# A change to a kernel

A Trainium2 kernel in raw Bass. Each change is traced through the code before it is run; then its result is given, and at the end why.

## The inputs

From the reference program:

~~~python
kernel_name = 'mk_gnn_resnorm_d2_gnn_r64_6af5fe'
~~~

The reference program's inputs, by name, type and shape:

~~~text
x: float32 [512, 128]
src: int32 [16896]
dst: int32 [16896]
edge_type_3: int32 [16896]
edge_weight: float32 [16896]
L0_gnn_conv1_wih: float32 [512, 128]
L0_gnn_conv1_whh: float32 [512, 128]
L0_gnn_conv1_bih: float32 [512]
L0_gnn_conv1_bhh: float32 [512]
L0_gnn_conv1_wl: float32 [128, 128]
L0_gnn_conv1_bl: float32 [128]
L0_gnn_conv1_wr: float32 [128, 128]
L0_gnn_conv2_wih: float32 [512, 128]
L0_gnn_conv2_whh: float32 [512, 128]
L0_gnn_conv2_bih: float32 [512]
L0_gnn_conv2_bhh: float32 [512]
L0_gnn_conv2_wl: float32 [128, 128]
L0_gnn_conv2_bl: float32 [128]
L0_gnn_conv2_wr: float32 [128, 128]
L1_gnn_weight: float32 [3, 128, 128]
~~~

## The kernel

This version passes the check below. Parts that the changes do not touch are left out, as marked.

~~~python
from contextlib import ExitStack
import numpy as np
import concourse.bass as bass
from concourse import mybir
F32 = mybir.dt.float32
F16 = mybir.dt.float16
I32 = mybir.dt.int32
ACT = mybir.ActivationFunctionType
ALU = mybir.AluOpType
P = 128
H_SCALE = 2.0 ** 8
W_SCALE = 2.0 ** 7
G_SCALE = H_SCALE * W_SCALE
X_SCALE = 2.0 ** 4
WX_SCALE = G_SCALE / X_SCALE
EPS = 1e-5
LO = 32
WARM = 6
DIRECT = (1, 3, 12)
BY_ONEHOT = (0,) + DIRECT
GATE_I, GATE_F, GATE_G, GATE_O = range(4)
BANKS = ((GATE_I, GATE_F), (GATE_G, GATE_O))
def build_program(nc, x, src, rel, turned_x, direct_rows, step_columns, src_cols, rel_cols, dst_cols, norm_cols,
                  bias_columns, bias_rows, turned_wih, turned_whh, turned_lin, bl, rgcn_w, out):
    N, C = x.shape
    E = src.shape[0]
    T = E // N
    NR = rgcn_w.shape[0]
    K = N // P
    G = 4 * C
    HN = N // 2
    XS = len(BY_ONEHOT)
    DEEP = 5
    SLOTS = DEEP * K
    fetched = [(l, t) for l in range(2) for t in range(1, T) if t not in DIRECT]
    TILES = E // P
    NM = 12
    GR = NM // 2
    BLOCKS = TILES // NM + 1
    SIZES = (GR,) + (NM,) * (BLOCKS - 2) + (TILES - GR - NM * (BLOCKS - 2),)
    ENDS = ((0, GR),) + ((0, GR, NM),) * (BLOCKS - 2) + ((0, 4, 6),)
    PE_TILES = (6, 5, 4, 5, 4, 5, 4, 5, 4, 5, 4, 3)
    NPE, NG = max(PE_TILES), max(size - by_pe for size, by_pe in zip(SIZES, PE_TILES))
    FIRST = tuple(sum(SIZES[:c]) for c in range(BLOCKS))
    PE_FIRST = tuple(sum(PE_TILES[:c]) for c in range(BLOCKS + 1))
    PT = PE_FIRST[BLOCKS]
    GT = TILES - PT
    PICK_BLOCKS = (0, 5, 9, BLOCKS)
    PICK_PIECES = (3, 4, 1)
    AHEAD = 4
    assert C == P and len(PE_TILES) == BLOCKS and N == G and NM <= SLOTS
    gate_table = [nc.dram_tensor(f"gate_table{l}", (N, G), F32, kind="Internal").ap() for l in range(2)]
    msg_table = nc.dram_tensor("msg_table", (N, NR * C), F32, kind="Internal").ap()
    msg_rows = msg_table.rearrange("n (r c) -> (n r) c", c=C)
    code_table = nc.dram_tensor("code_table", (PT, P), F16, kind="Internal").ap()
    with ExitStack() as ctx:
        early, recurrent_only = ctx.enter_context(ExitStack()), ctx.enter_context(ExitStack())
        def sb_early(name, shape, dt):
            return early.enter_context(nc.sbuf_tensor(name, shape, dt))
        def sb_recurrent(name, shape, dt):
            return recurrent_only.enter_context(nc.sbuf_tensor(name, shape, dt))
        def sb(name, shape, dt):
            return ctx.enter_context(nc.sbuf_tensor(name, shape, dt))
        def sem(name):
            return ctx.enter_context(nc.semaphore(name))
        def pair(name):
            return [sem(f"{name}_{h}") for h in range(2)]
        gates = ctx.enter_context(nc.psum_tensor("gates", [P, 2, 2, 2 * HN], F32))
        work = ctx.enter_context(nc.psum_tensor("work", [P, 4, 512], F32))
        gate_bank = [gates[:, b // 2, b % 2, :] for b in range(4)]
        table_bank = [[gate_bank[2], gate_bank[3], work[:, 2, :], work[:, 3, :]],
                      [gate_bank[0], gate_bank[1], gate_bank[2], work[:, 2, :]]]
        src_bank = [gate_bank[0], gate_bank[1], work[:, 2, :], work[:, 3, :]]
        sage_bank = [work[:, 2, 0:HN], work[:, 1, 0:HN]]
        x_bank = [gate_bank[3][:, 0:HN], work[:, 3, 0:HN]]
        sum_bank = [work[:, b, 0:HN] for b in (3, 2)]
        turned_bank = [work[:, b, 0:HN] for b in (1, 0)]
        whhT = [sb_early(f"whhT{l}", [P, G], F32) for l in range(2)]
        lin_in = sb_early("lin_in", [P, 4, C], F32)
        src_direct = sb_early("src_direct", [XS, N], I32)
        bias_in = sb_early("bias_in", [2, 2, G], F32)
        src_rows16 = sb_early("src_rows16", [XS, N], F16)
        row_pick = sb_early("row_pick", [XS, XS], F16)
        src_direct16 = sb_early("src_direct16", [P, XS, N], F16)
        early.close()
        pick_onehot = [sb("pick_onehot0", [P, K, PE_FIRST[PICK_BLOCKS[1]] * P], F16)]
        msg_hi = sb("msg_hi", [P, AHEAD, GR, C], F16)
        wih_hi = [sb_recurrent(f"wih_hi{l}", [P, G], F16) for l in (1, 0)][::-1]
        wih_lo = [sb_recurrent(f"wih_lo{l}", [P, G], F16) for l in range(2)]
        src_onehot = sb_recurrent("src_onehot", [P, XS, K, N], F16)
        x_hi = sb_recurrent("x_hi", [P, K, C], F16)
        x_lo = sb_recurrent("x_lo", [P, K, C], F16)
        xg_hi = sb_recurrent("xg_hi", [P, 2, N], F16)
        xg_lo = sb_recurrent("xg_lo", [P, 2, N], F16)
        act_g = sb_recurrent("act_g", [P, 2, HN], F32)
# ... lines 96 to 115 left out
        bias_cols = sb("bias_cols", [P, 2, 4], F32)
# ... lines 117 to 139 left out
        block_iota = sb("block_iota", [P, K], F32)
# ... lines 141 to 189 left out
        src_taken = sem("src_taken")
        onehot_built = sem("onehot_built")
# ... lines 192 to 197 left out
        xg_hi_ready = sem("xg_hi_ready")
        xg_lo_ready = sem("xg_lo_ready")
# ... lines 200 to 206 left out
        rows_in = [sem(f"rows_in{s}") for s in range(SLOTS)]
# ... lines 208 to 253 left out
        def tiles_of(c):
            return [(True, n) for n in range(PE_TILES[c])] + [(False, n) for n in range(SIZES[c] - PE_TILES[c])]
        def pool_first(c):
            return FIRST[c] - PE_FIRST[c]
        def edge_column(c, m):
            by_pe, n = tiles_of(c)[m]
            column = PE_FIRST[c] + n if by_pe else PT + pool_first(c) + n
            return slice(column, column + 1)
        def slot_fills(c, n):
            return sum(SIZES[b] - PE_TILES[b] > n for b in range(c % 2, c + 1, 2))
        def pick_region(c):
            region = sum(c >= b for b in PICK_BLOCKS[1:])
            return region, PE_FIRST[c] - PE_FIRST[PICK_BLOCKS[region]]
        def pick_parts(c):
            half = (PE_TILES[c] + 1) // 2
            return (0, half), (half, PE_TILES[c])
        product_bank = [gate_bank[0], gate_bank[1], work[:, 0, :], work[:, 2, :], work[:, 3, :], gate_bank[2]]
        def relation(n, r):
            return product_bank[n][:, r * C:(r + 1) * C]
        def groups():
            return [(k, *group) for k, group in enumerate((c, first, end) for c, ends in enumerate(ENDS)
                                                          for first, end in zip(ends, ends[1:]))]
        def steps_done(l, t):
            return l * T + t + 1
        def store_half(engine, h):
            engine.wait_ge(result_ready, 2 * (h + 1))
            engine.dma_start(out[h * HN:(h + 1) * HN, :].rearrange("(k p) c -> p k c", p=P),
                             result[:, 2 * h:2 * (h + 1), :]).then_inc(result_stored, 16)
# ... lines 282 to 284 left out
            def store_chunk(l, k):
                sp.wait_ge(table_taken[k % 2], l * (K // 2) + k // 2 + 1)
                sp.dma_start(gate_table[l][k * P:(k + 1) * P, :], table_sb[:, k, :]).then_inc(table_stored, 16)
# ... lines 288 to 322 left out
        def _(pool):
# ... lines 324 to 329 left out
            pool.wait_ge(iota_ready, 2)
            pool.tensor_copy(block_iota[:, :], block_iota_i[:, :]).then_inc(iota_ready, 1)
            pool.memset(eps_col[:, :], EPS).then_inc(eps_ready, 1)
            pool.wait_ge(src_loaded, 16)
            for turn, (l, t) in enumerate(fetched):
                j = turn % DEEP
                if turn == 0 or fetched[turn - 1][0] != l:
                    pool.wait_ge(table_stored, 16 * K * (l + 1))
                if turn >= DEEP:
                    pool.wait_ge(gates1[1], steps_done(*fetched[turn - DEEP]))
                for k in range(K):
                    pool.indirect_dma_start(
                        rows[:, j * K + k, :], None, gate_table[l],
                        bass.IndirectOffsetOnAxis(src_steps[:, t, k:k + 1], axis=0)
                        ).then_inc(rows_in[j * K + k], 16)
            pool.wait_ge(edge_ready, 2)
            pool.wait_ge(msg_stored, 16 * K)
            for c in range(BLOCKS):
                for n in range(SIZES[c] - PE_TILES[c]):
                    if c >= 3:
                        pool.wait_ge(rows_taken, pool_first(c - 2) + min(n + 1, SIZES[c - 2] - PE_TILES[c - 2]))
                    pool.indirect_dma_start(
                        edge_rows[:, c % 2, n, :], None, msg_rows,
                        bass.IndirectOffsetOnAxis(msg_index[:, pool_first(c) + n:pool_first(c) + n + 1], axis=0)
                        ).then_inc(edge_rows_in[c % 2][n], 16)
        @block.scalar
        def _(act):
# ... lines 357 to 359 left out
            act.preload_act_table(ACT.Sigmoid)
            def high_of_wih(l):
                act.wait_ge(wih_loaded[l], 16)
                act.activation(wih_hi[l][:, :], wihT[l][:, :], ACT.Copy, scale=WX_SCALE).then_inc(wih_hi_ready, 1)
            def high_of_x(half, nodes):
                act.activation(x_hi[:, half, :].rearrange("p k c -> p (k c)"), nodes, ACT.Copy, scale=X_SCALE
                               ).then_inc(x_hi_ready, 1)
            def take_x(l, e):
                act.wait_ge(x_gathered[0], l * XS + e + 1)
                act.activation(xg_hi[:, e % 2, :], work[:, 0, :], ACT.Copy).then_inc(xg_hi_ready, 1)
            def table_part(l, k):
                act.wait_ge(projected, l * K + k + 1)
                act.activation(table_sb[:, k, :], table_bank[l][k], ACT.Copy, scale=G_SCALE).then_inc(table_taken[k % 2], 1)
            def take_src(e):
                act.wait_ge(src_spread, e + 1)
                act.activation(src_direct16[:, e, :], src_bank[e], ACT.Copy).then_inc(src_taken, 1)
            take_src(0)
            high_of_wih(0)
            take_src(1)
            act.wait_ge(nodes_loaded, 16)
            high_of_x(slice(0, K), x_nodes[:, :, :].rearrange("p k c -> p (k c)"))
            table_part(0, 0)
            table_part(0, 2)
            act.wait_ge(whh_loaded[0], 16)
            act.activation(whh_hi[0][:, :], whhT[0][:, :], ACT.Copy, scale=W_SCALE).then_inc(whh_hi_ready, 1)
            take_x(0, 0)
            take_src(2)
            def tanh_of_cell(h, counted):
                act.wait_ge(c_ready[h], counted)
                act.activation(tanh_c[:, h, :], cell[:, h, :], ACT.Tanh).then_inc(tanh_ready[h], 1)
            def high_of_h(h, counted):
                act.wait_ge(h_full_ready[h], counted)
                act.activation(h_hi[:, h, :], h_full[:, h, :], ACT.Copy).then_inc(h_hi_ready[h], 1)
            def gates_i_f(h, counted):
                act.wait_ge(gates0[h], counted)
                act.activation(act_if[:, h, :], gates[:, h, 0, :], ACT.Sigmoid, scale=1 / G_SCALE).then_inc(if_ready[h], 1)
            def biased_i_f(l, h, counted, wanted):
                act.wait_ge(gates0[h], counted)
                for gate in wanted:
                    ins = act.activation(act_if[:, h, gate * HN:(gate + 1) * HN], gates[:, h, 0, gate * HN:(gate + 1) * HN],
                                         ACT.Sigmoid, scale=1 / G_SCALE, bias=bias_cols[:, l, gate:gate + 1])
                ins.then_inc(if_ready[h], 1)
            def gate_g(h, counted, bias):
                act.wait_ge(gates1[h], counted)
                act.activation(act_g[:, h, :], gates[:, h, 1, 0:HN], ACT.Tanh, scale=1 / G_SCALE, bias=bias
                               ).then_inc(g_ready[h], 1)
            def gate_o(h, bias):
                act.activation(act_o[:, h, :], gates[:, h, 1, HN:], ACT.Sigmoid, scale=1 / G_SCALE, bias=bias
                               ).then_inc(o_ready[h], 1)
            act.wait_ge(cols_ready, 1)
            for l in range(2):
                for t in range(T):
                    now = l * T + t + 1
                    by_onehot = t in BY_ONEHOT
                    bias_g, bias_o = ((bias_cols[:, l, gate:gate + 1] for gate in (GATE_G, GATE_O)) if by_onehot
                                      else (0.0, 0.0))
                    if t > 0:
                        high_of_h(1, now - 1)
                        if t + 1 in DIRECT:
                            take_x(l, DIRECT.index(t + 1) + 1)
                    if l == 0 and t == 1:
                        take_src(3)
                    if l == 0 and t == DIRECT[1]:
                        act.wait_ge(lin_loaded, 16)
                        for a, scale in enumerate((1 / H_SCALE, 1.0) * 2):
                            act.activation(linT[:, a, :], lin_in[:, a, :], ACT.Copy, scale=scale).then_inc(lin_ready, 1)
                    if l == 0 and t == DIRECT[2]:
                        high_of_wih(1)
                    if l == 1 and t == DIRECT[1]:
                        act.activation(rgcn_hi[:, :], rgcn_sb[:, :, :].rearrange("p r c -> p (r c)"), ACT.Copy,
                                       scale=W_SCALE).then_inc(rgcn_hi_ready, 1)
                    def i_f(h):
                        if by_onehot:
                            biased_i_f(l, h, now, (GATE_I, GATE_F) if t > 0 else (GATE_I,))
                        else:
                            gates_i_f(h, now)
                    i_f(0)
                    gate_g(0, now, bias_g)
                    gate_o(0, bias_o)
                    if t == 0:
                        tanh_of_cell(0, now)
                        take_x(l, 1)
                        high_of_h(0, now)
                        i_f(1)
                        gate_g(1, now, bias_g)
                        gate_o(1, bias_o)
                    else:
                        i_f(1)
                        gate_g(1, now, bias_g)
                        tanh_of_cell(0, now)
                        gate_o(1, bias_o)
                        if t + 1 < T:
                            high_of_h(0, now)
                    tanh_of_cell(1, now)
                def sage_relu(h):
                    act.wait_ge(sage_done, h + 1)
                    act.activation(h1T[:, h * HN:(h + 1) * HN], sage_bank[h], ACT.Relu,
                                   bias=bl1_col[:, :]).then_inc(h1T_ready, 1)
                if l == 0:
                    act.wait_ge(bl_loaded, 48)
                    sage_relu(0)
                    sage_relu(1)
                    for h in range(2):
                        act.wait_ge(x_turned, h + 1)
                        high_of_x(slice(2 * h, 2 * h + 2), x_bank[h])
                    act.wait_ge(table_stored, 16 * K)
                    table_part(1, 0)
                    table_part(1, 1)
                    take_x(1, 0)
                    table_part(1, 2)
                    table_part(1, 3)
            act.preload_act_table(ACT.Sqrt)
            act.wait_ge(turned_sum_done, 1)
            act.activation(yT[:, 0:HN], turned_bank[0], ACT.Copy).then_inc(yT_ready[0], 1)
            def norm_std(counted):
                act.wait_ge(ln, counted)
                act.activation(std[:, :], mean_var[:, :, 1], ACT.Sqrt, bias=eps_col[:, :]).then_inc(ln_std, 1)
            act.wait_ge(eps_ready, 1)
            norm_std(2 * K)
            def take_table(k):
                act.wait_ge(msg_projected, k + 1)
                act.activation(table2_sb[:, k, :], gate_bank[k][:, 0:NR * C], ACT.Copy, scale=rstd[:, k:k + 1]
                               ).then_inc(msg_taken[0], 1)
            def high_of_x2(half):
                act.wait_ge(x2_ready, 2 * half + 2)
                act.activation(x2_hi[:, 2 * half:2 * half + 2, :].rearrange("p k c -> p (k c)"),
                               x2[:, 2 * half:2 * half + 2, :].rearrange("p k c -> p (k c)"), ACT.Copy, scale=X_SCALE
                               ).then_inc(x2_hi_ready, 1)
# ... lines 488 to 492 left out
            def take_picked(c):
                for h, (first, end) in enumerate(pick_parts(c)):
                    banks = work[:, 2 * h:2 * h + 2, :] if c == 0 else gates[:, h, :, :]
                    act.wait_ge(x2_picked, 2 * c + h + 1)
                    act.activation(picked[:, :, first * P:end * P], banks[:, :, 0:(end - first) * P], ACT.Copy
                                   ).then_inc(picked_taken, 1)
            act.wait_ge(scales_ready, NR + 1)
            take_picked(0)
            for k, c, first, end in groups():
# ... lines 502 to 520 left out
                if first == 0:
                    act.wait_ge(relations_added, PE_FIRST[c + 1])
                act.activation(msg_hi[:, k % AHEAD, 0:end - first, :], msg_full[:, k % 2, 0:end - first, :], ACT.Copy).then_inc(msg_hi_ready, 1)
                if c == 0:
                    take_picked(1)
# ... lines 526 to 532 left out
        def _(dve):
            def high_of_whh(l):
                dve.wait_ge(whh_loaded[l], 16)
                dve.tensor_scalar(whh_hi[l][:, :], whhT[l][:, :], W_SCALE, None,
                                  op0=ALU.mult).then_inc(whh_hi_ready, 1)
            def low_of_wih(l):
                dve.wait_ge(wih_hi_ready, l + 1)
                dve.scalar_tensor_tensor(wih_lo[l][:, :], wihT[l][:, :], WX_SCALE, wih_hi[l][:, :],
                                         op0=ALU.mult, op1=ALU.subtract).then_inc(wih_lo_ready, 1)
            def low_of_x(half, nodes, counted):
                dve.wait_ge(x_hi_ready, counted)
                dve.scalar_tensor_tensor(x_lo[:, half, :].rearrange("p k c -> p (k c)"), nodes, X_SCALE,
                                         x_hi[:, half, :].rearrange("p k c -> p (k c)"),
                                         op0=ALU.mult, op1=ALU.subtract).then_inc(x_lo_ready, 1)
            def low_of_whh(l):
                dve.wait_ge(whh_hi_ready, l + 1)
                dve.scalar_tensor_tensor(whh_lo[l][:, :], whhT[l][:, :], W_SCALE, whh_hi[l][:, :],
                                         op0=ALU.mult, op1=ALU.subtract).then_inc(whh_lo_ready, 1)
            def take_x(l, e):
                dve.wait_ge(x_gathered[1], l * XS + e + 1)
                dve.tensor_copy(xg_lo[:, e % 2, :], work[:, 1, :]).then_inc(xg_lo_ready, 1)
            def build_onehot(e):
                dve.wait_ge(src_taken, e + 1)
                for b in range(K):
                    ins = dve.tensor_scalar(src_onehot[:, e, b, :], src_direct16[:, e, :], block_iota[:, b:b + 1],
                                            None, op0=ALU.is_equal)
                ins.then_inc(onehot_built, 1)
            def high_of_bias(l):
                dve.wait_ge(bias_zeroed, 1)
                dve.wait_ge(bias_loaded, 16)
                dve.tensor_copy(bias_parts[0:2, l, :], bias_in[:, l, :]).then_inc(bias_ready, 1)
            def low_of_bias(l):
                dve.wait_ge(bias_ready, 2 * l + 1)
                dve.tensor_tensor(bias_parts[LO:LO + 2, l, :], bias_in[:, l, :], bias_parts[0:2, l, :],
                                  ALU.subtract).then_inc(bias_ready, 1)
# ... lines 568 to 584 left out
            for k in range(1, K, 2):
                dve.wait_ge(projected, k + 1)
                dve.tensor_scalar(table_sb[:, k, :], table_bank[0][k], G_SCALE, None, op0=ALU.mult).then_inc(table_taken[1], 1)
            build_onehot(1)
            take_x(0, 0)
            low_of_whh(0)
            def build_pick(region, n):
                piece, b = divmod(n, K)
                base, tiles = PE_FIRST[PICK_BLOCKS[region]], PE_FIRST[PICK_BLOCKS[region + 1]] - PE_FIRST[PICK_BLOCKS[region]]
                first, end = (q * tiles // PICK_PIECES[region] for q in (piece, piece + 1))
                dve.tensor_scalar(pick_onehot[region][:, b, first * P:end * P], code[:, (base + first) * P:(base + end) * P],
                                  block_iota[:, b:b + 1], None, op0=ALU.is_equal).then_inc(pick_onehot_ready, 1)
            def centre_weights():
                dve.wait_ge(mean_ready, 1)
                dve.tensor_tensor(rgcn_centred[:, :], rgcn_sb[:, :, :].rearrange("p r c -> p (r c)"),
                                  work[:, 0, 0:NR * C], ALU.subtract).then_inc(centred_ready, 1)
            def new_h(h, counted):
                dve.wait_ge(tanh_ready[h], counted)
                dve.scalar_tensor_tensor(h_full[:, h, :], act_o[:, h, :], H_SCALE, tanh_c[:, h, :],
                                         op0=ALU.mult, op1=ALU.mult).then_inc(h_full_ready[h], 1)
            def low_of_h(h, counted):
                dve.wait_ge(h_hi_ready[h], counted)
                dve.tensor_tensor(h_lo[:, h, :], h_full[:, h, :], h_hi[:, h, :], ALU.subtract
                                  ).then_inc(h_lo_ready[h], 1)
            def first_cell(h):
                dve.wait_ge(g_ready[h], l * T + 1)
                dve.tensor_tensor(cell[:, h, :], act_if[:, h, 0:HN], act_g[:, h, :], ALU.mult).then_inc(c_ready[h], 1)
            def build_picks(blocks):
                if l == 1:
                    for b in blocks:
                        build_pick(0, b)
            def products(h, now):
                dve.wait_ge(if_ready[h], now)
                dve.tensor_tensor(prod_fc[:, h, :], act_if[:, h, HN:], cell[:, h, :], ALU.mult)
                dve.wait_ge(g_ready[h], now)
                dve.tensor_tensor(prod_ig[:, h, :], act_if[:, h, 0:HN], act_g[:, h, :], ALU.mult
                                  ).then_inc(ig_ready[h], 1)
            def new_cell(h, step):
                dve.wait_ge(ig_ready[h], step)
                dve.tensor_tensor(cell[:, h, :], prod_ig[:, h, :], prod_fc[:, h, :], ALU.add
                                  ).then_inc(c_ready[h], 1)
            def before_steps(l):
                if l == 1:
                    centre_weights()
                    for h in range(2):
                        low_of_x(slice(2 * h, 2 * h + 2), x_bank[h], 2 + h)
                    take_x(1, 0)
                    dve.wait_ge(code_loaded, 16 * BLOCKS)
            def beside_first_layer(t):
                if t == 4:
                    dve.tensor_copy(node_iota[:, :], node_iota_i[:, :])
                elif t == 5:
                    dve.wait_ge(edges_loaded, 96)
                    dve.tensor_copy(code_tiles[:, :], src_tiles[:, :]).then_inc(code_computed, 1)
                elif t == 6:
                    dve.tensor_copy(dst_f[:, :], dst_edges[:, :]).then_inc(edge_ready, 1)
                elif t == 7:
                    dve.scalar_tensor_tensor(msg_index[:, :], src_edges[:, :], float(NR), rel_edges[:, :],
                                             op0=ALU.mult, op1=ALU.add).then_inc(edge_ready, 1)
                elif t == 10:
                    high_of_bias(1)
                elif t == 11:
                    low_of_bias(1)
                elif t == 18:
                    dve.wait_ge(bl_loaded, 48)
                    dve.wait_ge(x_loaded, 16)
                    dve.tensor_scalar(xT_biased[:, :], xT[:, :], bl2_col[:, :], None, op0=ALU.add
                                      ).then_inc(residual_ready, 1)
                elif 19 <= t < 19 + K:
                    dve.wait_ge(nodes_loaded, 16)
                    dve.tensor_tensor(x_nodes[:, t - 19, :], x_nodes[:, t - 19, :], bl2_rows[:, :], ALU.add
                                      ).then_inc(residual_ready, 1)
                elif t == DIRECT[2]:
                    high_of_whh(1)
                    low_of_whh(1)
                    low_of_wih(1)
                elif t == 23:
                    dve.tensor_scalar(norm_scaled[:, :], norm_edges[:, 0:PT], 1 / (X_SCALE * W_SCALE), None, op0=ALU.mult
                                      ).then_inc(scales_ready, 1)
                elif 24 <= t < 24 + NR:
                    dve.wait_ge(scales_ready, 1)
                    dve.scalar_tensor_tensor(pick_scale[:, t - 24, :], rel_picked[:, :], float(t - 24), norm_scaled[:, :],
                                             op0=ALU.is_equal, op1=ALU.mult).then_inc(scales_ready, 1)
            for l in range(2):
                before_steps(l)
                build_picks(range(0, 6))
                first_cell(0)
                new_h(0, l * T + 1)
                take_x(l, 1)
                low_of_h(0, l * (T - 1) + 1)
                first_cell(1)
                new_h(1, l * T + 1)
                for t in range(1, T):
                    now, step = l * T + t + 1, l * (T - 1) + t
                    spare = [s for s in range(DIRECT[1] + 6, T) if s not in DIRECT]
                    if l == 1 and t in spare[:K * PICK_PIECES[1]]:
                        build_pick(1, spare.index(t))
                    if l == 0:
                        beside_first_layer(t)
                    low_of_h(1, step)
                    if t + 1 in DIRECT:
                        take_x(l, DIRECT.index(t + 1) + 1)
                    if l == 0 and t in DIRECT[:-1]:
                        build_onehot(DIRECT.index(t) + 2)
                    elif l == 1 and t in DIRECT:
                        build_picks(range(2 * DIRECT.index(t) + 6, 2 * DIRECT.index(t) + 8))
                        if t == DIRECT[2]:
                            dve.wait_ge(rgcn_hi_ready, 1)
                            dve.scalar_tensor_tensor(rgcn_lo[:, :], rgcn_sb[:, :, :].rearrange("p r c -> p (r c)"), W_SCALE,
                                                     rgcn_hi[:, :], op0=ALU.mult, op1=ALU.subtract).then_inc(rgcn_lo_ready, 1)
                    products(0, now)
                    new_cell(0, step)
                    products(1, now)
                    new_h(0, now)
                    new_cell(1, step)
                    if t + 1 < T:
                        low_of_h(0, step + 1)
                    new_h(1, now)
            steps = [0]
            def link(ins):
                steps[0] += 1
                ins.then_inc(ln, 1)
            def count_stats(chunks):
                for k in chunks:
                    link(dve.bn_stats(stats[:, k, :], summed(k)))
            def aggregate(chunks, counted):
                for n, k in enumerate(chunks):
                    dve.wait_ge(ln, counted + n + 1)
                    link(dve.bn_aggr(mean_var[:, k, :], stats[:, k, :]))
            def deviation(which):
                dve.wait_ge(ln_std, which + 1)
                link(dve.reciprocal(rstd[:, :], std[:, :]))
                dve.wait_ge(ln, steps[0])
            def summed(k):
                return sum_bank[k // 2][:, k % 2 * P:(k % 2 + 1) * P]
            def normalise(dest, ready):
                for k in range(K):
                    dve.tensor_scalar(dest[:, k, :], summed(k), mean_var[:, k, 0:1], rstd[:, k:k + 1],
                                      op0=ALU.subtract, op1=ALU.mult).then_inc(ready, 1)
# ... lines 724 to 731 left out
            def take_table(k):
                dve.wait_ge(msg_projected, k + 1)
                dve.tensor_scalar(table2_sb[:, k, :], gate_bank[k][:, 0:NR * C], rstd[:, k:k + 1], None,
                                  op0=ALU.mult).then_inc(msg_taken[1], 1)
# ... lines 736 to 744 left out
            def build_dst(k, c, first, end):
                if k >= AHEAD:
                    dve.wait_ge(msg_free, k - AHEAD + 1)
                for m in range(first, end):
                    dve.tensor_scalar(dst_onehot[k % AHEAD * GR + m - first], node_iota[:, :], dst_f[:, edge_column(c, m)], None,
                                      op0=ALU.is_equal).then_inc(onehot_ready, 1)
            def add_relation(c, k, n, r):
                counted = PE_FIRST[c] + n + 1
                if r == 1:
                    dve.wait_ge(first_relation, counted)
                else:
                    dve.wait_ge(second_relation, counted)
                dve.scalar_tensor_tensor(msg_full[:, k % 2, n, :], relation(n, r), pick_scale[:, r, edge_column(c, n)],
                                         msg_full[:, k % 2, n, :], op0=ALU.mult, op1=ALU.add
                                         ).then_inc((second_relation, relations_added)[r - 1], 1)
# ... lines 760 to 782 left out
        def _(pe):
            def add_bias(l, k, first=False, last=False):
                return pe.matmul(table_bank[l][k], ones16[:, :], bias_parts[:, l, :], start=first, stop=last,
                                 skip_group_check=True)
            def project(l, inT, k, first=False, last=False):
                return pe.matmul(table_bank[l][k], inT[:, k * P:(k + 1) * P], wihT[l][:, :], start=first, stop=last,
                                 skip_group_check=True)
            def keep_warm(bank, n):
                for _ in range(n):
                    pe.matmul(bank, zeros16[:, 0:P], zeros16[:, :], start=True, stop=True)
            pe.wait_ge(warm_ready, 1)
            keep_warm(work[:, 0, :], WARM)
            def gather_x(l, e):
                pe.wait_ge(onehot_built, e + 1)
                for part, x_part in enumerate((x_hi, x_lo)):
                    for k in range(K):
                        pe.wait_ge((x_hi_ready, x_lo_ready)[part], 1 if l == 0 else 2 + k // 2)
                        mm = pe.matmul(work[:, part, :], x_part[:, k, :], src_onehot[:, e, k, :], start=(k == 0),
                                       stop=(k == K - 1), skip_group_check=True)
                    mm.then_inc(x_gathered[part], 1)
            def gathered_part(l, e, h, b, last=False):
                for q, gate in enumerate(BANKS[b]):
                    for n, (w, x_part) in enumerate(((wih_hi, xg_hi), (wih_lo, xg_hi), (wih_hi, xg_lo))):
                        mm = pe.matmul(gates[:, h, b, q * HN:(q + 1) * HN], w[l][:, gate * P:(gate + 1) * P],
                                       x_part[:, e % 2, h * HN:(h + 1) * HN], start=(q == 0 and n == 0),
                                       stop=(last and q == 1 and n == 2), skip_group_check=True)
                return mm
            def gathered_taken(l, e):
                pe.wait_ge(xg_hi_ready, l * XS + e + 1)
                pe.wait_ge(xg_lo_ready, l * XS + e + 1)
            def first_gates(l):
                gathered_taken(l, 0)
                for h in range(2):
                    if h or l:
                        pe.wait_ge(table_taken[0], 1 if l == 0 else K)
                        pe.wait_ge(table_taken[1], 1 if l == 0 else K // 2 + 1)
                    gathered_part(l, 0, h, 0, True).then_inc(gates0[h], 1)
                    gathered_part(l, 0, h, 1, True).then_inc(gates1[h], 1)
                    if h == 0:
                        gather_x(l, 1)
            def spread_src(e):
                if e in (2, 3):
                    pe.wait_ge(table_taken[e % 2], K // 2)
                pe.matmul(src_bank[e], row_pick[:, e:e + 1].to_broadcast([XS, P]), src_rows16[:, :], start=True, stop=True
                          ).then_inc(src_spread, 1)
            pe.wait_ge(src_rows_ready, 1)
            spread_src(0)
            spread_src(1)
            keep_warm(work[:, 0, :], 1)
            pe.wait_ge(x_loaded, 16)
            pe.wait_ge(wih_loaded[0], 16)
            for k in range(K):
                project(0, xT, k, first=True)
            pe.wait_ge(bias_ready, 2)
            for k in range(K):
                add_bias(0, k, last=True).then_inc(projected, 1)
            gather_x(0, 0)
            spread_src(2)
            pe.wait_ge(wih_hi_ready, 1)
            pe.wait_ge(wih_lo_ready, 1)
            pe.wait_ge(src_taken, 2)
            first_gates(0)
            pe.wait_ge(ident_ready, 2)
            pe.wait_ge(whh_hi_ready, 1)
            pe.wait_ge(whh_lo_ready, 1)
            for l in range(2):
                hi, lo = whh_hi[l], whh_lo[l]
                def input_part(h, b):
                    for q, gate in enumerate(BANKS[b]):
                        for k in range(2):
                            pe.matmul(gates[:, h, b, q * HN + k * P:q * HN + (k + 1) * P],
                                      rows[:, j * K + 2 * h + k, gate * P:(gate + 1) * P], ident[:, :], is_transpose=True,
                                      start=(q == 0 and k == 0), stop=False, skip_group_check=True)
                def products(h, b, weights, state, last=False):
                    for q, gate in enumerate(BANKS[b]):
                        for w in weights:
                            mm = pe.matmul(gates[:, h, b, q * HN:(q + 1) * HN], w[:, gate * P:(gate + 1) * P],
                                           state[:, h, :], start=False, stop=last and q == 1,
                                           skip_group_check=True)
                    return mm
                def recurrent(h, split):
                    pe.wait_ge(h_hi_ready[h], split)
                    products(h, 0, (hi, lo), h_hi)
                    pe.wait_ge(h_lo_ready[h], split)
                    products(h, 0, (hi,), h_lo, True).then_inc(gates0[h], 1)
                    products(h, 1, (hi, lo), h_hi)
                    products(h, 1, (hi,), h_lo, True).then_inc(gates1[h], 1)
                for t in range(1, T):
                    before = l * T + t
                    if t in DIRECT:
                        e = DIRECT.index(t) + 1
                        gathered_taken(l, e)
                        for h in range(2):
                            pe.wait_ge(if_ready[h], before)
                            gathered_part(l, e, h, 0)
                            pe.wait_ge(o_ready[h], before)
                            gathered_part(l, e, h, 1)
                    else:
                        turn = fetched.index((l, t))
                        j = turn % DEEP
                        for h in range(2):
                            for k in (2 * h, 2 * h + 1):
                                pe.wait_ge(rows_in[j * K + k], 16 * (turn // DEEP + 1))
                            pe.wait_ge(if_ready[h], before)
                            input_part(h, 0)
                            pe.wait_ge(o_ready[h], before)
                            input_part(h, 1)
                            if h == 0 and t + 1 in DIRECT:
                                gather_x(l, DIRECT.index(t + 1) + 1)
                    if l == 0 and t == 1:
                        spread_src(3)
                    if l == 1 and t == 20:
                        pe.wait_ge(residual_ready, 1)
                        pe.matmul(turned_bank[0], ident[:, :], xT_biased[:, 0:HN], start=True, stop=False, skip_group_check=True)
                    for h in range(2):
                        recurrent(h, l * (T - 1) + t)
                def linear_turned(h):
                    pe.matmul(turned_bank[h], linT[:, 3, :], h1T[:, h * HN:(h + 1) * HN], start=(h == 1), stop=False,
                              skip_group_check=True)
                def sage_node_major(h):
                    pe.wait_ge(h_full_ready[h], T * (l + 1))
                    for k in range(2):
                        mm = pe.matmul(sum_bank[h][:, k * P:(k + 1) * P], h_full[:, h, k * P:(k + 1) * P],
                                       linT[:, 2, :], start=False, stop=(k == 1), skip_group_check=True)
                    mm.then_inc(sage_done, 1)
                def sage_turned_sum(h):
                    pe.matmul(turned_bank[h], linT[:, 2, :], h_full[:, h, :], start=False, stop=True,
                              skip_group_check=True).then_inc(turned_sum_done, 1)
                def sage_turned(h):
                    pe.wait_ge(h_full_ready[h], T * (l + 1))
                    pe.matmul(sage_bank[h], linT[:, 0, :], h_full[:, h, :], start=False, stop=True,
                              skip_group_check=True).then_inc(sage_done, 1)
                if l == 0:
# ... lines 916 to 925 left out
                    pe.wait_ge(lin_ready, 4)
                    pe.wait_ge(src_taken, XS)
                    for h in range(2):
                        pe.matmul(sage_bank[h], linT[:, 1, :], xT[:, h * HN:(h + 1) * HN], start=True, stop=False,
# ... lines 930 to 935 left out
                    def turn_x(h):
                        for n in range(2):
                            k = 2 * h + n
                            mm = pe.transpose(x_bank[h][:, n * P:(n + 1) * P], h1T[:, k * P:(k + 1) * P], ident[:, :])
                        mm.then_inc(x_turned, 1)
                    sage_turned(1)
                    pe.wait_ge(h1T_ready, 1)
# ... lines 943 to 968 left out
            for k in range(K):
                pe.wait_ge(yT_ready[k // 2], 1)
                pe.matmul(gate_bank[k][:, 0:NR * C], yT[:, k * P:(k + 1) * P], rgcn_centred[:, :], start=True, stop=True
                          ).then_inc(msg_projected, 1)
            def pick_bank(c, h, part):
                return work[:, 2 * h + part, :] if c == 0 else gates[:, h, part, :]
            def pick(c):
                region, skipped = pick_region(c)
                pe.wait_ge(pick_onehot_ready, K * sum(PICK_PIECES[:region + 1]))
                if c >= 1:
                    pe.wait_ge(relations_added, PE_FIRST[c - 1] + 2)
                for h, ends in enumerate(pick_parts(c)):
# ... lines 981 to 986 left out
                    for part, x2_part in enumerate((x2_hi, x2_lo)):
                        for k in range(K):
                            if c == 0 and h == 0:
                                pe.wait_ge((x2_hi_ready, x2_lo_ready)[part], 1 + k // 2)
                            mm = pe.matmul(pick_bank(c, h, part)[:, 0:end - first], x2_part[:, k, :], pick_onehot[region][:, k, first:end],
                                           start=(k == 0), stop=(k == K - 1))
                    mm.then_inc(x2_picked, 1)
            table_in_bank = {0: 0, 1: 1, 5: 2}
            def multiply(c):
                for n in range(PE_TILES[c]):
                    if n in (0, pick_parts(c)[1][0]):
                        pe.wait_ge(picked_taken, 2 * c + (1 if n == 0 else 2))
                    if n == 0 and c >= 1:
                        pe.wait_ge(relations_added, PE_FIRST[c])
                    if c == 0 and n in table_in_bank:
                        pe.wait_ge(msg_taken[table_in_bank[n] % 2], table_in_bank[n] // 2 + 1)
                    for i, (part, w) in enumerate(((0, rgcn_hi), (0, rgcn_lo), (1, rgcn_hi))):
                        mm = pe.matmul(product_bank[n][:, 0:NR * C], picked[:, part, n * P:(n + 1) * P], w[:, :],
                                       start=(i == 0), stop=(i == 2))
                    mm.then_inc(multiplied, 1)
            def add_messages(k, count, part):
                for m in range(count):
                    mm = pe.matmul(work[:, 1, :], part[:, k % AHEAD, m, :], dst_onehot[k % AHEAD * GR + m], start=False, stop=False,
                                   skip_group_check=True)
                return mm
# ... lines 1012 to 1032 left out
            for h in range(2):
                pe.wait_ge(aggT_ready, h + 1)
                for k in range(2):
                    mm = pe.matmul(sum_bank[h][:, k * P:(k + 1) * P], aggT[:, h * HN + k * P:h * HN + (k + 1) * P],
                                   ident[:, :], start=False, stop=(k == 1), skip_group_check=True)
                mm.then_inc(agg_turned, 1)
_LSTM = ["wih", "whh", "bih", "bhh", "wl", "bl", "wr"]
_INS = (["x", "src", "dst", "edge_type_3", "edge_weight"]
# ... lines 1041 to 1057 left out
def kernel(**inputs):
# ... lines 1059 to 1062 left out
    for name in _INS:
        a = np.ascontiguousarray(inputs[name])
        arrays[f"in_{name}"] = a
        aps[name] = nc.dram_tensor(f"in_{name}", a.shape, mybir.dt.from_np(a.dtype), kind="ExternalInput").ap()
    out = nc.dram_tensor("out", inputs["x"].shape, F32, kind="ExternalOutput").ap()
    laid = lay_out(arrays)
    for name, a in laid.items():
        arrays[name] = a
        aps[name] = nc.dram_tensor(name, a.shape, mybir.dt.from_np(a.dtype), kind="ExternalInput").ap()
# ... lines 1072 to 1080 left out
~~~

## The check

Each version is built for the chip and then run in the instruction-level simulator with its race detector on. The run must end, and the outputs must be finite and agree with the reference within bounds. A version can fail by a data race, a semaphore race, a deadlock, NaN or inf, wrong values, a read of memory that it has not written, or a refusal by the build. The simulator fills memory that was never written with NaN and refuses most reads of bytes that still belong to an earlier tile. The race detector takes semaphore waits and drains, with what follows from them, as order. Queue order serves between TensorE's matmuls and transposes, except in the row-tile case below; on another engine it does not order a compute instruction's write after an earlier compute instruction's read, whatever the distance. It also counts as data races, when nothing orders them, two engines on one PSUM bank and 32-partition quadrant, reads included; two matmuls from different row tiles of one tiling mode into one bank and quadrant; and two Pool instructions in which different Q7 cores both read or both write the same 16 partitions, the cores being counted from each operand's start partition. A wait on an engine's compute instruction covers its earlier compute instructions. Most reads of SBUF or PSUM bytes last written under another tensor's name are refused, padding included.

## Change 1, to the kernel above

~~~diff
--- before.py
+++ after.py
@@ -17,7 +17,8 @@
 LO = 32
 WARM = 6
 DIRECT = (1, 3, 12)
-BY_ONEHOT = (0,) + DIRECT
+HALF = 21
+BY_ONEHOT = (0,) + DIRECT + (HALF,)
 GATE_I, GATE_F, GATE_G, GATE_O = range(4)
 BANKS = ((GATE_I, GATE_F), (GATE_G, GATE_O))
 def build_program(nc, x, src, rel, turned_x, direct_rows, step_columns, src_cols, rel_cols, dst_cols, norm_cols,
@@ -33,6 +34,14 @@
     DEEP = 5
     SLOTS = DEEP * K
     fetched = [(l, t) for l in range(2) for t in range(1, T) if t not in DIRECT]
+    def gathered_tiles(t):
+        return range(K // 2, K) if t == HALF else range(K)
+    def picked_half(t, h):
+        return t in BY_ONEHOT[:-1] or (t == HALF and h == 0)
+    def picked_nodes(e):
+        return slice(0, HN if BY_ONEHOT[e] == HALF else N)
+    def rows_count(turn, k):
+        return sum(k in gathered_tiles(t) for u, (_, t) in enumerate(fetched[:turn + 1]) if u % DEEP == turn % DEEP)
     TILES = E // P
     NM = 12
     GR = NM // 2
@@ -70,7 +79,7 @@
         gate_bank = [gates[:, b // 2, b % 2, :] for b in range(4)]
         table_bank = [[gate_bank[2], gate_bank[3], work[:, 2, :], work[:, 3, :]],
                       [gate_bank[0], gate_bank[1], gate_bank[2], work[:, 2, :]]]
-        src_bank = [gate_bank[0], gate_bank[1], work[:, 2, :], work[:, 3, :]]
+        src_bank = [gate_bank[0], gate_bank[1], work[:, 2, :], work[:, 3, :], work[:, 2, :]]
         sage_bank = [work[:, 2, 0:HN], work[:, 1, 0:HN]]
         x_bank = [gate_bank[3][:, 0:HN], work[:, 3, 0:HN]]
         sum_bank = [work[:, b, 0:HN] for b in (3, 2)]
@@ -337,7 +346,7 @@
                     pool.wait_ge(table_stored, 16 * K * (l + 1))
                 if turn >= DEEP:
                     pool.wait_ge(gates1[1], steps_done(*fetched[turn - DEEP]))
-                for k in range(K):
+                for k in gathered_tiles(t):
                     pool.indirect_dma_start(
                         rows[:, j * K + k, :], None, gate_table[l],
                         bass.IndirectOffsetOnAxis(src_steps[:, t, k:k + 1], axis=0)
@@ -366,7 +375,7 @@
                                ).then_inc(x_hi_ready, 1)
             def take_x(l, e):
                 act.wait_ge(x_gathered[0], l * XS + e + 1)
-                act.activation(xg_hi[:, e % 2, :], work[:, 0, :], ACT.Copy).then_inc(xg_hi_ready, 1)
+                act.activation(xg_hi[:, e % 2, picked_nodes(e)], work[:, 0, picked_nodes(e)], ACT.Copy).then_inc(xg_hi_ready, 1)
             def table_part(l, k):
                 act.wait_ge(projected, l * K + k + 1)
                 act.activation(table_sb[:, k, :], table_bank[l][k], ACT.Copy, scale=G_SCALE).then_inc(table_taken[k % 2], 1)
@@ -410,15 +419,14 @@
             for l in range(2):
                 for t in range(T):
                     now = l * T + t + 1
-                    by_onehot = t in BY_ONEHOT
-                    bias_g, bias_o = ((bias_cols[:, l, gate:gate + 1] for gate in (GATE_G, GATE_O)) if by_onehot
-                                      else (0.0, 0.0))
+                    bias_g, bias_o = ([bias_cols[:, l, gate:gate + 1] if picked_half(t, h) else 0.0 for h in range(2)]
+                                      for gate in (GATE_G, GATE_O))
                     if t > 0:
                         high_of_h(1, now - 1)
                         if t + 1 in DIRECT:
                             take_x(l, DIRECT.index(t + 1) + 1)
-                    if l == 0 and t == 1:
-                        take_src(3)
+                    if l == 0 and t in (1, 2):
+                        take_src(t + 2)
                     if l == 0 and t == DIRECT[1]:
                         act.wait_ge(lin_loaded, 16)
                         for a, scale in enumerate((1 / H_SCALE, 1.0) * 2):
@@ -429,25 +437,25 @@
                         act.activation(rgcn_hi[:, :], rgcn_sb[:, :, :].rearrange("p r c -> p (r c)"), ACT.Copy,
                                        scale=W_SCALE).then_inc(rgcn_hi_ready, 1)
                     def i_f(h):
-                        if by_onehot:
+                        if picked_half(t, h):
                             biased_i_f(l, h, now, (GATE_I, GATE_F) if t > 0 else (GATE_I,))
                         else:
                             gates_i_f(h, now)
                     i_f(0)
-                    gate_g(0, now, bias_g)
-                    gate_o(0, bias_o)
+                    gate_g(0, now, bias_g[0])
+                    gate_o(0, bias_o[0])
                     if t == 0:
                         tanh_of_cell(0, now)
                         take_x(l, 1)
                         high_of_h(0, now)
                         i_f(1)
-                        gate_g(1, now, bias_g)
-                        gate_o(1, bias_o)
+                        gate_g(1, now, bias_g[1])
+                        gate_o(1, bias_o[1])
                     else:
                         i_f(1)
-                        gate_g(1, now, bias_g)
+                        gate_g(1, now, bias_g[1])
                         tanh_of_cell(0, now)
-                        gate_o(1, bias_o)
+                        gate_o(1, bias_o[1])
                         if t + 1 < T:
                             high_of_h(0, now)
                     tanh_of_cell(1, now)
@@ -550,7 +558,7 @@
                                          op0=ALU.mult, op1=ALU.subtract).then_inc(whh_lo_ready, 1)
             def take_x(l, e):
                 dve.wait_ge(x_gathered[1], l * XS + e + 1)
-                dve.tensor_copy(xg_lo[:, e % 2, :], work[:, 1, :]).then_inc(xg_lo_ready, 1)
+                dve.tensor_copy(xg_lo[:, e % 2, picked_nodes(e)], work[:, 1, picked_nodes(e)]).then_inc(xg_lo_ready, 1)
             def build_onehot(e):
                 dve.wait_ge(src_taken, e + 1)
                 for b in range(K):
@@ -645,6 +653,12 @@
                     high_of_bias(1)
                 elif t == 11:
                     low_of_bias(1)
+                elif 14 <= t < 14 + K:
+                    dve.wait_ge(src_taken, XS)
+                    ins = dve.tensor_scalar(src_onehot[:, XS - 1, t - 14, 0:HN], src_direct16[:, XS - 1, 0:HN],
+                                            block_iota[:, t - 14:t - 13], None, op0=ALU.is_equal)
+                    if t == 13 + K:
+                        ins.then_inc(onehot_built, 1)
                 elif t == 18:
                     dve.wait_ge(bl_loaded, 48)
                     dve.wait_ge(x_loaded, 16)
@@ -682,8 +696,8 @@
                     if l == 0:
                         beside_first_layer(t)
                     low_of_h(1, step)
-                    if t + 1 in DIRECT:
-                        take_x(l, DIRECT.index(t + 1) + 1)
+                    if t + 1 in BY_ONEHOT:
+                        take_x(l, BY_ONEHOT.index(t + 1))
                     if l == 0 and t in DIRECT[:-1]:
                         build_onehot(DIRECT.index(t) + 2)
                     elif l == 1 and t in DIRECT:
@@ -797,7 +811,7 @@
                 for part, x_part in enumerate((x_hi, x_lo)):
                     for k in range(K):
                         pe.wait_ge((x_hi_ready, x_lo_ready)[part], 1 if l == 0 else 2 + k // 2)
-                        mm = pe.matmul(work[:, part, :], x_part[:, k, :], src_onehot[:, e, k, :], start=(k == 0),
+                        mm = pe.matmul(work[:, part, picked_nodes(e)], x_part[:, k, :], src_onehot[:, e, k, picked_nodes(e)], start=(k == 0),
                                        stop=(k == K - 1), skip_group_check=True)
                     mm.then_inc(x_gathered[part], 1)
             def gathered_part(l, e, h, b, last=False):
@@ -823,6 +837,8 @@
             def spread_src(e):
                 if e in (2, 3):
                     pe.wait_ge(table_taken[e % 2], K // 2)
+                if e == 4:
+                    pe.wait_ge(src_taken, 3)
                 pe.matmul(src_bank[e], row_pick[:, e:e + 1].to_broadcast([XS, P]), src_rows16[:, :], start=True, stop=True
                           ).then_inc(src_spread, 1)
             pe.wait_ge(src_rows_ready, 1)
@@ -869,28 +885,29 @@
                     products(h, 1, (hi,), h_lo, True).then_inc(gates1[h], 1)
                 for t in range(1, T):
                     before = l * T + t
-                    if t in DIRECT:
-                        e = DIRECT.index(t) + 1
+                    if t in BY_ONEHOT:
+                        e = BY_ONEHOT.index(t)
                         gathered_taken(l, e)
-                        for h in range(2):
+                    if t not in DIRECT:
+                        turn = fetched.index((l, t))
+                        j = turn % DEEP
+                    for h in range(2):
+                        if picked_half(t, h):
                             pe.wait_ge(if_ready[h], before)
                             gathered_part(l, e, h, 0)
                             pe.wait_ge(o_ready[h], before)
                             gathered_part(l, e, h, 1)
-                    else:
-                        turn = fetched.index((l, t))
-                        j = turn % DEEP
-                        for h in range(2):
+                        else:
                             for k in (2 * h, 2 * h + 1):
-                                pe.wait_ge(rows_in[j * K + k], 16 * (turn // DEEP + 1))
+                                pe.wait_ge(rows_in[j * K + k], 16 * rows_count(turn, k))
                             pe.wait_ge(if_ready[h], before)
                             input_part(h, 0)
                             pe.wait_ge(o_ready[h], before)
                             input_part(h, 1)
-                            if h == 0 and t + 1 in DIRECT:
-                                gather_x(l, DIRECT.index(t + 1) + 1)
-                    if l == 0 and t == 1:
-                        spread_src(3)
+                            if h == 0 and t + 1 in BY_ONEHOT:
+                                gather_x(l, BY_ONEHOT.index(t + 1))
+                    if l == 0 and t in (1, 2):
+                        spread_src(t + 2)
                     if l == 1 and t == 20:
                         pe.wait_ge(residual_ready, 1)
                         pe.matmul(turned_bank[0], ident[:, :], xT_biased[:, 0:HN], start=True, stop=False, skip_group_check=True)
~~~

### Trace

1. The diff, in order.
 - `BY_ONEHOT` becomes (0, 1, 3, 12, 21), so `XS` goes from 4 to 5. This resizes `src_direct`, `src_rows16`, `row_pick`, `src_direct16` and `src_onehot`.
 - New helpers: `gathered_tiles`, `picked_half`, `picked_nodes`, `rows_count`.
 - `src_bank` gains a fifth entry, `work[:, 2, :]`.
 - Pool fetches only tiles 2 and 3 at t = 21, touching `rows` and `rows_in`.
 - ACT: `take_x` is sliced by `picked_nodes`, biases are chosen per half, and `take_src(t + 2)` runs at t = 1 and 2.
 - DVE: `take_x` is sliced, the fifth one-hot is built at t = 14..17, and `take_x` is called for `t + 1 in BY_ONEHOT`.
 - PE: `gather_x` is sliced, `spread_src(4)` is added, the input part is chosen per half, and `gather_x` runs for `t + 1 in BY_ONEHOT`.

2. Sizes. `table_bank` and `G = 4 * C` with `N == G` give N = 512, K = 4, HN = 256. `src_onehot` grows by 4 * 512 * 2 = 4096 bytes per partition and `src_direct16` by 1024. The early tensors are 4096 + 2048 + 2048 + 4096 + 1024 + a small `row_pick` + 5120, about 18.4 KB. They are overlaid after `early.close()` by `pick_onehot0`, of 4 * 24 * 128 * 2 = 24576 bytes. That tensor is first written by `build_picks` in layer 1, so reading `src_direct16` at layer 0, t = 14..17 is safe. The full SBUF total cannot be formed because many allocations are left out. `lay_out` and the code filling `row_pick` are unseen too.

3. Pool and `rows_in`. For l = 0, t = 21, `fetched.index` is 21 - 1 - 3 = 17, so j = 2. Turns 2, 7, 12 and 17 share the slot.
 - Tiles 2 and 3 receive four increments, and `rows_count(17, 2)` is 4, so PE waits for 64. Pool issues exactly that.
 - Tiles 0 and 1 receive three by then. Turn 22 makes their count 4, and `rows_count(22, 0)` is also 4.
 - Slot reuse still waits on `gates1[1]`, after both halves. The counts close.

4. Can `spread_src(4)` overwrite bank 2 of `work` early? It is issued at l = 0, t = 2 with `pe.wait_ge(src_taken, 3)`. The third increment is `take_src(2)`, the reader of the same bank.
 - ACT at t = 2 first does `take_x(0, 2)`, whose gather PE issues after half 0 at t = 2. It then does `take_src(4)`, waiting `src_spread` at 5.
 - PE reaches the spread after waiting only on step 1's `if_ready` and `o_ready`. There is no cycle here.
 - `sage_bank[0]` on bank 2 is guarded by `pe.wait_ge(src_taken, XS)`, now 5.

5. Fifth one-hot. `build_onehot` runs for e = 0, 1, 2 (t = 1) and 3 (t = 3), giving `onehot_built` = 4. The new branch waits `src_taken` 5 and writes blocks 0..3 at t = 14..17, with the increment at t = 17. That gives 5. `gather_x(0, 4)` waits `onehot_built` 5 and reads columns 0:HN only, which are the written ones. The operands are SBUF fp16 with a [P, 1] scalar, the same form as `build_onehot`.

6. Does every new gather have both takers? PE at t = 20 has `t + 1 in BY_ONEHOT` true and issues `gather_x(0, 4)`, raising both `x_gathered` semaphores to 5. DVE at t = 20 has `take_x(l, BY_ONEHOT.index(t + 1))`, so `xg_lo_ready` becomes 5. ACT still reads:
 - `if t + 1 in DIRECT:`
 - `take_x(l, DIRECT.index(t + 1) + 1)`
 `DIRECT` is still (1, 3, 12), so at t = 20 ACT takes nothing. Its layer 0 calls are `take_x(0, 0)`, `take_x(l, 1)` at t = 0, e = 2 at t = 2 and e = 3 at t = 11. `xg_hi_ready` stops at 4.

7. What does PE demand? At t = 21, `t in BY_ONEHOT` gives e = 4, and `gathered_taken(0, 4)` waits `xg_hi_ready` for 0 * 5 + 4 + 1 = 5. The only increment of `xg_hi_ready` is ACT's `take_x`, and the ACT calls inside the time loop are fully printed. The next call is `take_x(1, 0)`, after ACT's whole layer 0.

8. Can ACT reach `take_x(1, 0)` first? At t = 21 ACT runs `biased_i_f(0, 0, 22, ...)`, which waits `gates0[0]` for 22. That increment comes from PE's `recurrent(0, 21)` at t = 21, behind the blocked wait. ACT stops, and DVE stops in `products(0, 22)` at `if_ready[0]`. Pool cannot help, as it does not touch `xg_hi_ready`. T exceeds 21, since `beside_first_layer` needs t up to 24 + NR - 1, so the step exists. The wait never ends.

9. Does anything earlier in layer 0 fail?
 - `xg_lo[:, 0, 0:256]` is rewritten by DVE at t = 20. PE's e = 2 readers ran at t = 3, before `gates0` increments that reached DVE through ACT.
 - `gather_x(0, 4)` rewrites banks 0 and 1 of `work`. The earlier readers were covered by `gathered_taken(0, 3)` at t = 12.
 - The per-half bias lists agree with `picked_half` on PE: half 0 of t = 21 takes the bias column, half 1 takes 0.0. The elif ranges 14..17, 18 and 19..22 do not meet, and t = 12 stays outside them.
 Nothing printed fails before t = 21.

10. Layer 1 holds a second fault, unreachable here. At l = 1, t = 20, PE gathers x_lo products into `work[:, 1, 0:HN]`. It then issues the `turned_bank[0]` matmul with `start=True`. `turned_bank[0]` is `work[:, 1, 0:HN]`, and no wait on DVE's `take_x(1, 4)` stands between them. That would be a PSUM race and a wrong low part.

11. Ranking. The missing ACT take at layer 0, t = 20 stops PE one step later on every schedule. The bank 1 overwrite belongs to layer 1 and comes after it. The forecast is a run that stops with PE waiting for `xg_hi_ready` to reach 5, ACT on `gates0[0]` and DVE on `if_ready[0]`.

Verdict before the run: it deadlocks (chance of passing: 2 in 100).

### Result

The version deadlocked.

~~~text
DeadlockException: Deadlock detected!
simulate(): machine quiescent with 29 timeline(s) still parked — deadlock:
  core 0 I-1603: parked on SemWait { wait: SyncWait { sync_type: semaphore, id: 165, ant_name: Some("gates0_0"), wait_mode: sem_ge_imm, wait_value: Some(22), wait_reg: None }, receive_overhead_ns: 8 }
  core 0 I-3375: parked on SemWait { wait: SyncWait { sync_type: semaphore, id: 169, ant_name: Some("if_ready_0"), wait_mode: sem_ge_imm, wait_value: Some(22), wait_reg: None }, receive_overhead_ns: 7 }
[cut]
~~~

## Trying a fix

Step 6 found it: ACT's `if t + 1 in DIRECT:` skips t = 20. The message's `gates0_0` at 22 and `if_ready_0` at 22 are steps 8's waits. ACT needs the `BY_ONEHOT` test. Step 10's overwrite of `turned_bank[0]` also needs moving behind `gathered_taken(1, 4)`.

~~~diff
--- before.py
+++ after.py
@@ -424,6 +424,6 @@
                     if t > 0:
                         high_of_h(1, now - 1)
-                        if t + 1 in DIRECT:
-                            take_x(l, DIRECT.index(t + 1) + 1)
+                        if t + 1 in BY_ONEHOT:
+                            take_x(l, BY_ONEHOT.index(t + 1))
                     if l == 0 and t in (1, 2):
                         take_src(t + 2)
@@ -909,5 +909,5 @@
                     if l == 0 and t in (1, 2):
                         spread_src(t + 2)
-                    if l == 1 and t == 20:
+                    if l == 1 and t == HALF:
                         pe.wait_ge(residual_ready, 1)
                         pe.matmul(turned_bank[0], ident[:, :], xT_biased[:, 0:HN], start=True, stop=False, skip_group_check=True)
~~~

ACT now takes e = 4 in each layer, so `xg_hi_ready` reaches 5 and 10. At l = 1, t = 21, PE has waited on `xg_lo_ready` 10 before `start=True` on bank 1, so DVE's read is over. The gather waits on nothing that ACT or DVE supplies later. The remaining risk is left-out lines, such as an allocation placed over one-hot or x tiles now read later in layer 1. It is modest beside printed counts that all close. Chance of passing: 84 in 100.

The patched version passed the check.

The run confirms that no wait stays unmet and that the checker reports no race; the patched version was not run on a chip. The first hunk cures the deadlock and keeps the whole change. The second hunk was not tested alone, so the run does not prove that it was needed. It gives up the `turned_bank[0]` matmul's place in step 20; a wait on `xg_lo_ready` before that matmul there would order it too.

## Why change 1 failed

The deciding rule comes from the code: a `wait_ge` needs increments that add up to at least the value it asks for. Before the change, `BY_ONEHOT` after its first entry equalled `DIRECT`, so the same ACT test matched every gather issued in the loop over t >= 1; e = 0 and 1 have their own calls. A chip would hang as well, because no instruction that could run raises the count.

The trace in hindsight. The forecast was right. Steps 6 to 8 decided it.

Step 4 is false twice. "PE reaches the spread after waiting only on step 1's `if_ready` and `o_ready`": at t = 2 PE also waits on `rows_in` for all four tiles and, in `gather_x(0, 2)`, on `onehot_built` at 3, and `spread_src(4)` waits for `src_taken` at 3. "ACT at t = 2 first does `take_x(0, 2)`": `high_of_h(1, 2)` precedes it. Neither changes the result.

Step 5's `build_onehot(0)` lies in left-out lines.

Step 10's layer 1 race stands in the code, but no run reached it. The patched version lacks it: the matmul moved to t = 21, after `gathered_taken(1, 4)` has waited for `xg_lo_ready` in the same step.

To carry over. When a step is added to a list that several engines' loops test for membership, check that every producer and taker still acts for that step, whichever list or test it uses, and count each semaphore's increments against the new wait value. Then check whether the new gather's PSUM banks were already reused at that step.
